# A change to a kernel

A Trainium2 kernel in raw Bass. Each change is traced through the code before it is run; then its result is given, and at the end why.

## The inputs

The reference program's inputs, by name, type and shape:

~~~text
L0_attn_tokens: float32 [1, 2048, 128]
L0_attn_wq: float32 [8, 128, 64]
L0_attn_wk: float32 [8, 128, 64]
L0_attn_wv: float32 [8, 128, 64]
L0_attn_wo: float32 [8, 64, 128]
L0_attn_w_lr: float32 [128, 2]
L0_attn_w_target: float32 [128, 128]
L0_attn_w_gates: float32 [128, 8]
L0_attn_rms_w: float32 [128]
L0_ffn_Wg: float32 [128, 16]
L0_ffn_W1: float32 [16, 128, 256]
L0_ffn_b1: float32 [16, 256]
L0_ffn_W11: float32 [16, 128, 256]
L0_ffn_b11: float32 [16, 256]
L0_ffn_W2: float32 [16, 256, 128]
L0_ffn_b2: float32 [16, 128]
L0_ffn_Ws1: float32 [128, 512]
L0_ffn_bs1: float32 [512]
L0_ffn_Ws11: float32 [128, 512]
L0_ffn_bs11: float32 [512]
L0_ffn_Ws2: float32 [512, 128]
L0_ffn_bs2: float32 [128]
~~~

## The kernel

This version passes the check below. Parts that the changes do not touch are left out, as marked.

~~~python
import concourse.bass as bass
from concourse import mybir
from contextlib import ExitStack
def attention_moe_layer(nc, tokens, wq, wk, wv, wo, w_gates, rms_w, Wg, W1, b1, W11, b11, W2, b2,
                        Ws1, bs1, Ws11, bs11, Ws2, bs2, out):
    f32, f32r, bf16 = mybir.dt.float32, mybir.dt.float32r, mybir.dt.bfloat16
    i32, u32 = mybir.dt.int32, mybir.dt.uint32
    ALU, ACT, X = mybir.AluOpType, mybir.ActivationFunctionType, mybir.AxisListType.X
    P = 128
    N, D = tokens.shape[1], tokens.shape[2]
    HEADS, DH = wq.shape[0], wq.shape[2]
    E, H = W1.shape[0], W1.shape[2]
    HS = Ws1.shape[1]
    NT = N // P
    PAIRS = HEADS // 2
    BANK = 512
    BT = BANK // P
    NC = N // BANK
    TOPK = 2
    UP = 2 * H
    HB = H // P
    SB = HS // P
    SLOT_TILES = TOPK * N // P + E
    SLOTS = SLOT_TILES * P
    ROUND = 4
    ROUNDS = SLOT_TILES // ROUND + 1
    IDS = 8
    RMS_EPS = 2.0 ** -23
    LN_EPS = 1e-5
    SCALE = DH ** -0.5
    MASKED = -1e30
    ORDER = list(range(0, NT, 2)) + list(reversed(range(1, NT, 2)))
    chunks = [[(c, min(BANK, (t + 1) * P - c * BANK)) for c in range(t // BT + 1)] for t in ORDER]
    GROUPS = 2 * sum(len(c) for c in chunks)
    PROJECTIONS = 3 * NC
    FILLS = GROUPS + PROJECTIONS
    KQ_FILLS = PROJECTIONS - NC
    FREED = FILLS - NC
    RING = 4
    K, Q, V = range(3)
# ... lines 41 to 44 left out
    def group_end(s, h):
        return first[s, h] + len(chunks[s])
# ... lines 47 to 49 left out
    NORM_ORDER = sorted(range(NC), key=lambda c: max(s for s in range(NT) if ORDER[s] // BT == c))
# ... lines 51 to 70 left out
    START = [("project", w, 0, c, 0) for c in range(NC) for w in (K, Q)] + [("project", V, 0, c, 0) for c in range(NC)]
    fork = min(project_at)
    HEAD = [x for s in range(fork) for x in step_units(s, False)]
    MORE = [x for s in range(fork, NT + 3) for x in step_units(s, True)]
    LAST = [x for s in range(fork, NT + 3) for x in step_units(s, False)] + [("turn_x", 0, 0, c, 0) for c in (n0, n1)]
    def numbered(units, stages):
        return {x: n for n, x in enumerate(x for x in units if x[0] in stages)}
# ... lines 78 to 82 left out
    def started(*unit):
        return unit, start_fill_of[unit], start_fill_of[unit]
# ... lines 85 to 87 left out
    with ctx:
        def sb(name, shape, dt, stack=ctx):
            return stack.enter_context(nc.sbuf_tensor(name, shape, dt))
        def sem(name):
            return ctx.enter_context(nc.semaphore(name))
# ... lines 93 to 105 left out
        ident_b = sb("ident_b", [P, P], bf16)
        mask_b = sb("mask_b", [P, P], bf16)
        stat = sb("stat", [P, 4, NT], f32)
        bias_e = sb("bias_e", [E, UP + D], f32)
        bias_r = sb("bias_r", [E, UP + D], f32)
        bias_s = sb("bias_s", [E, 3, UP + D], bf16)
        bias_rows = sb("bias_rows", [3, E * (UP + D)], bf16)
        bs_col = sb("bs_col", [P, 2, SB], f32)
        bs2_all = sb("bs2_all", [P, D], f32)
        ones3 = sb("ones3", [3, P], bf16)
# ... lines 116 to 138 left out
        moe = ExitStack()
        xT = sb("xT", [P, N], f32, moe)
        w_up = sb("w_up", [P, E, UP], f32, moe)
# ... lines 142 to 153 left out
        before = sb("before", [P, E * NT + 1], f32, moe)
# ... lines 155 to 161 left out
        slot = sb("slot", [P, TOPK, NT], u32, moe)
# ... lines 163 to 165 left out
        exp_i = sb("exp_i", [1, ROUNDS * IDS], i32, moe)
        gat = sb("gat", [P, 4, NT], f32, moe)
        sil_s = sb("sil_s", [P, 2, BANK], f32, moe)
        act_s = sb("act_s", [P, 2, SB, BANK], f32, moe)
        xg = sb("xg", [P, 2, D + 1], f32, moe)
        row_all = sb("row_all", [P, SLOT_TILES], i32, moe)
        row_now = sb("row_now", [P, 2], u32, moe)
        xgT = sb("xgT", [P, 2, P], f32, moe)
        sil = sb("sil", [P, 2, H], f32, moe)
        hid = sb("hid", [P, 2, H], f32, moe)
        hidT = sb("hidT", [P, 2, H], f32, moe)
        y_sb = sb("y_sb", [P, 2, D], f32, moe)
        yg = act_s[:, :, :, :].rearrange("p k m (j d) -> p k (m j) d", d=D)
        moe.close()
        x_sorted = nc.dram_tensor("x_sorted", (SLOTS, D + 1), f32, kind="Internal").ap()
        y_rows = nc.dram_tensor("y_rows", (TOPK * N + SLOTS, D), f32, kind="Internal").ap()
        def bank(name):
            return ctx.enter_context(nc.psum_tensor(name, [P, BANK], f32))
        ps_s = [bank(f"ps_s{i}") for i in range(RING)]
        ps_t = [bank(f"ps_t{i}") for i in range(2)]
        ps_o = [bank(f"ps_o{i}") for i in range(2)]
        def up_bank(n, a):
            return ((ps_s[1], ps_s[2]), (ps_s[3], ps_o[1]))[n % 2][a]
        def logit_bank(c):
            return ps_t[1] if c == n3 else ps_s[0]
        def x_bank(i):
            return ps_t[0] if i == NC - 1 else ps_s[NC - 1 - i]
        x_in = [sem(f"x_in{c}") for c in range(NC)]
        start_w, w_in, wo_in, gw_in = sem("start_w"), sem("w_in"), sem("wo_in"), sem("gw_in")
        moe_in, shw_in, bias_in, brow_in = sem("moe_in"), sem("shw_in"), sem("bias_in"), sem("brow_in")
        out_done = sem("out_done")
        zero_set, zfill, consts, ident_set = sem("zero_set"), sem("zfill"), sem("consts"), sem("ident_set")
        pool_step = sem("pool_step")
        dve_step, act_step = sem("dve_step"), sem("act_step")
        bias_split = sem("bias_split")
        ms_ready, std_ready, rms_ready, xn_ready, xnT_ready, tT_ready = (sem(n) for n in (
            "ms_ready", "std_ready", "rms_ready", "xn_ready", "xnT_ready", "tT_ready"))
        z_ready, ez_ready, gate_ready = sem("z_ready"), sem("ez_ready"), sem("gate_ready")
# ... lines 204 to 212 left out
        routed_ready, count_psum, slots_ready, expert_ready = (sem(n) for n in (
            "routed_ready", "count_psum", "slots_ready", "expert_ready"))
        scattered, rows_ready = sem("scattered"), sem("rows_ready")
        shared_set = sem("shared_set")
        row_noted, row_set, sent = sem("row_noted"), sem("row_set"), sem("sent")
        yg_in = [sem(f"yg_in{c}") for c in range(NC)]
        up_s, sil_done, act_done, down_s, shared_done = (sem(n) for n in (
            "up_s", "sil_done", "act_done", "down_s", "shared_done"))
        xg_in = [sem(f"xg_in{b}") for b in range(2)]
        y_out = [sem(f"y_out{b}") for b in range(2)]
        xgT_psum, xgT_ready, up_e, sil_e, hid_e = (sem(n) for n in (
            "xgT_psum", "xgT_ready", "up_e", "sil_e", "hid_e"))
        hidT_psum, hidT_ready, down_e, y_ready = (sem(n) for n in (
            "hidT_psum", "hidT_ready", "down_e", "y_ready"))
        fin_var, fin_std, fin_ready = sem("fin_var"), sem("fin_std"), sem("fin_ready")
        def loaded(n, b):
            return (n + (2 - b)) * 8
        def expert_slots(engine, slot):
            slot(0, -1, up=False, turn_hidden=False, down=False)
            slot(0, 0, turn_hidden=False, down=False)
            slot(0, 1, down=False)
            slot(0, 2)
            slot(0, 3)
            with engine.Fori(1, ROUNDS - 2) as r:
                for j in range(ROUND):
                    slot(r, j)
            slot(ROUNDS - 2, 0)
            slot(ROUNDS - 2, 1)
            slot(ROUNDS - 2, 2)
            slot(ROUNDS - 2, 3, turn_next=False)
            slot(ROUNDS - 1, 0, up=False, turn_next=False)
            slot(ROUNDS - 1, 1, up=False, turn_next=False, turn_hidden=False)
        ONE = 1
        block = ctx.enter_context(nc.Block())
        @block.sync
        def _(sp):
# ... lines 249 to 261 left out
            sp.dma_start(wv_sb[:, :].rearrange("d (h e) -> d h e", h=HEADS),
                         wv.rearrange("h d e -> d h e")).then_inc(w_in, 16)
            sp.dma_start(wo_sb[:, :, :], wo.rearrange("(n a) e d -> (a e) n d", a=2)).then_inc(wo_in, 16)
            sp.dma_start(bias_e[:, 0:H], b1).then_inc(bias_in, 16)
            sp.dma_start(bias_e[:, H:UP], b11).then_inc(bias_in, 16)
            sp.dma_start(bias_e[:, UP:], b2).then_inc(bias_in, 16)
            with nc.allow_non_contiguous_dma("a column of biases on each partition, 1 KB"):
                sp.dma_start(bs_col[:, 0, :], bs1.rearrange("(m p) -> p m", p=P)).then_inc(shw_in, 16)
                sp.dma_start(bs_col[:, 1, :], bs11.rearrange("(m p) -> p m", p=P)).then_inc(shw_in, 16)
# ... lines 271 to 274 left out
            def k_across(unit, highs, frees):
                c = unit[3]
                cols = slice(c * BANK, (c + 1) * BANK)
                for k_part, part_ready, count in ((k_h, high, highs + 1), (k_l, freed, frees + 1)):
                    sp.wait_ge(part_ready, count)
                    for h in range(2):
                        rows, other = slice(h * DH, (h + 1) * DH), slice((1 - h) * DH, (2 - h) * DH)
                        sp.dma_start(k_part[h][other, cols].bitcast(f32),
                                     k_part[h][rows, cols].bitcast(f32)).then_inc(k_twice, 16)
            for x in START:
                if x[1] == K:
# ... lines 286 to 295 left out
            with nc.allow_non_contiguous_dma("one number of each row, 24 KB"):
                sp.dma_start(x_sorted.rearrange("(n p) d -> p n d", p=P)[:, :, D].bitcast(i32),
                             empty_row[:, :]).then_inc(zfill, 16)
            sp.wait_ge(bias_split, 5)
            for k in range(3):
                sp.dma_start(bias_rows[k:k + 1, :].rearrange("a (e n) -> a e n", e=E),
                             bias_s[:, k, :]).then_inc(brow_in, 16)
            sp.wait_ge(freed, ONE + KQ_FILLS + (PAIRS - 1) * FREED + GROUPS)
            sp.dma_start(w_up[:, :, 0:H], W1.rearrange("e d h -> d e h")).then_inc(moe_in, 16)
            sp.dma_start(w_up[:, :, H:], W11.rearrange("e d h -> d e h")).then_inc(moe_in, 16)
            sp.dma_start(w_down[:, :, :, :], W2.rearrange("e (m p) d -> p e m d", p=P)).then_inc(moe_in, 16)
            sp.wait_ge(scattered, 16 * TOPK * NT)
            for b in range(2):
                sp.dma_start(xg[:, b, :], x_sorted[b * P:(b + 1) * P, :]).then_inc(xg_in[b], 16)
            with sp.Fori(1, SLOT_TILES // 2) as i:
                for b in range(2):
                    sp.wait_ge(xgT_psum, i * 2 + (b - 1))
                    sp.wait_ge(row_noted, i * 2 + (b - 1))
                    sp.dma_start(xg[:, b, :], x_sorted[bass.ds(i * (2 * P) + b * P, P), :]).then_inc(xg_in[b], 16)
            for b in range(2):
                sp.wait_ge(y_out[b], 16 * (SLOT_TILES // 2))
            for c in range(NC):
                for k in range(TOPK):
# ... lines 319 to 327 left out
        def _(pool):
            nc.gpsimd.memset(ident[:, :], 0.0).then_inc(pool_step, 1)
            nc.gpsimd.memset(mask_b[:, :], 0.0).then_inc(pool_step, 1)
            nc.gpsimd.memset(tri_b[:, :], 1.0).then_inc(pool_step, 1)
            nc.gpsimd.memset(ones_b[:, :], 1.0).then_inc(consts, 1)
            nc.gpsimd.memset(ones3[:, :], 1.0).then_inc(consts, 1)
            nc.gpsimd.memset(zeros[:, :], 0.0).then_inc(zero_set, 1)
# ... lines 335 to 347 left out
            nc.gpsimd.affine_select(out=tri_b[:, :], in_=tri_b[:, :], compare_op=ALU.is_gt, fill=0.0,
                                    base=0, pattern=[[1, P]], channel_multiplier=-1).then_inc(consts, 1)
            pool.wait_ge(w_in, 48)
            pool.wait_ge(wo_in, 16)
            def project_weights(p):
                for n, w in enumerate((wk_sb, wq_sb)):
                    nc.gpsimd.tensor_copy(wkq_p[:, n, :].rearrange("d (a e) -> d a e", a=2),
                                          w[:, bass.ds(p * 2, 2), :]).then_inc(pair_w, 1)
            def out_weights(p):
                nc.gpsimd.tensor_copy(wo_p[:, :], wo_sb[:, bass.ds(p, 1), :]
                                      .rearrange("d a e -> d (a e)")).then_inc(pair_wo, 1)
            out_weights(0)
            pool.wait_ge(bias_in, 48)
            splits = [0]
            def split(ins):
                splits[0] += 1
                ins.then_inc(bias_split, 1)
                pool.wait_ge(bias_split, splits[0])
            split(nc.gpsimd.tensor_copy(bias_s[:, 0, :], bias_e[:, :]))
            split(nc.gpsimd.tensor_tensor(bias_r[:, :], bias_e[:, :], bias_s[:, 0, :], ALU.subtract))
            split(nc.gpsimd.tensor_copy(bias_s[:, 1, :], bias_r[:, :]))
            split(nc.gpsimd.tensor_tensor(bias_e[:, :], bias_r[:, :], bias_s[:, 1, :], ALU.subtract))
            split(nc.gpsimd.tensor_copy(bias_s[:, 2, :], bias_e[:, :]))
            with pool.Fori(1, PAIRS) as p:
                pool.wait_ge(fill, (p - 1) * FILLS + PROJECTIONS)
                project_weights(p)
                pool.wait_ge(wo_done, p * NT + ONE)
                out_weights(p)
            pool.wait_ge(acc_done, ONE + PAIRS * NT)
            nc.gpsimd.iota(ie[:, :, :], pattern=[[0, NT], [1, E]], base=0, channel_multiplier=0,
                           allow_small_or_imprecise_dtypes=True).then_inc(pool_step, 1)
            nc.gpsimd.iota(it[:, :, :, :], pattern=[[ROUND, ROUNDS], [1, IDS], [0, E]], base=-2, channel_multiplier=0,
                           allow_small_or_imprecise_dtypes=True).then_inc(pool_step, 1)
            nc.gpsimd.iota(rows[:, :, :, D].bitcast(i32), pattern=[[N, TOPK], [P, NT]], base=0,
                           channel_multiplier=1).then_inc(pool_step, 1)
            nc.gpsimd.memset(counts[:, 0:1], 0.0).then_inc(pool_step, 1)
            nc.gpsimd.memset(ones_row[:, :], 1.0).then_inc(pool_step, 1)
            pool.wait_ge(shw_in, 16 * 6)
            for i, c in enumerate(NORM_ORDER):
                cols = slice(c * BT, (c + 1) * BT)
                pool.wait_ge(x1_ready, BT * (i + 1))
                nc.gpsimd.tensor_tensor(shared[:, cols, :], rows[:, 0, cols, 0:D],
                                        bs2_all[:, :].unsqueeze(1).to_broadcast([P, BT, D]), ALU.add).then_inc(shared_set, 1)
# ... lines 391 to 399 left out
            def send(n, b):
                pool.wait_ge(row_noted, n + 1)
                nc.gpsimd.tensor_copy(row_now[:, b:b + 1], row_all[:, bass.ds(n, 1)]).then_inc(row_set, 1)
                pool.wait_ge(row_set, n + 1)
                pool.wait_ge(y_ready, n + 1)
                pool.sem_inc(sent, 1)
                nc.gpsimd.indirect_dma_start(
                    out=y_rows, out_offset=bass.IndirectOffsetOnAxis(ap=row_now[:, b:b + 1], axis=0),
                    in_=y_sb[:, b, :], in_offset=None).then_inc(y_out[b], 16)
# ... lines 409 to 415 left out
        def _(act):
# ... lines 417 to 447 left out
            def norm(stage, c):
                i, cols = NORM_ORDER.index(c), slice(c * BT, (c + 1) * BT)
                if stage == "stats":
                    act.wait_ge(var_ready, i + 1)
                    nc.scalar.activation(rstd[:, 0, cols], rstd[:, 1, cols], ACT.Sqrt).then_inc(ln_std, 1)
                elif stage == "turn_x":
                    act.wait_ge(x1T_psum, i + 1)
                    nc.scalar.activation(xT[:, c * BANK:(c + 1) * BANK], x_bank(i)[:, :], ACT.Copy).then_inc(x1T_ready, 1)
                else:
                    act.wait_ge(x1_ready, BT * (i + 1))
                    nc.scalar.activation(rows[:, 1, cols, 0:D], rows[:, 0, cols, 0:D], ACT.Copy).then_inc(rows_ready, 1)
            with act.Fori(0, PAIRS) as p:
                def exps(s, h):
                    w = (ORDER[s] + 1) * P
                    row = slice(2 * s + h, 2 * s + h + 1)
                    act.wait_ge(row_max, p * (2 * NT) + (2 * s + h + 1))
                    nc.scalar.activation(probs[s % 2][h][:, 0:w], probs[s % 2][h][:, 0:w], ACT.Exp,
                                         bias=nmax[:, row], scale=SCALE,
                                         accum_out=rsum[:, row]).then_inc(exp_done, 1)
                def move(s, h, c, w):
                    g = first[s, h] + c
                    if g % 2 == 0:
                        if s >= 2:
                            act.wait_ge(pv_done, p * NT + (ONE + s - 1))
                        act.wait_ge(turned, p * GROUPS + (ONE + g + 1))
                        nc.scalar.activation(
                            probsT[s % 2][h][:, c * BT:c * BT + w // P, :].rearrange("p n i -> p (n i)"),
                            ps_t[0][:, 0:w], ACT.Copy).then_inc(moved0, 1)
                def unload(s):
                    act.wait_ge(pv_done, p * NT + (ONE + s + 1))
                    act.wait_ge(wo_done, p * NT + (ONE + max(s - 1, 0)))
                    for h in range(2):
                        rows = slice(h * DH, (h + 1) * DH)
                        nc.scalar.activation(outT[s % 2][h][rows, :], ps_o[s % 2][rows, 0:P], ACT.Copy).then_inc(out_ready, 1)
# ... lines 482 to 503 left out
            norm("norm", n3)
            act.wait_ge(shw_in, 16 * 6)
            act.wait_ge(acc_done, ONE + PAIRS * NT)
            for n in range(NC * SB):
                m = n % SB
                act.wait_ge(up_s, n + 1)
                if n >= 2:
                    act.wait_ge(act_done, n - 1)
                nc.scalar.activation(sil_s[:, n % 2, :], up_bank(n, 0)[:, :], ACT.Silu,
                                     bias=bs_col[:, 0, m:m + 1]).then_inc(sil_done, 1)
            def expert_slot(r, j, up=True, turn_next=True, turn_hidden=True, down=True):
                n, b, o = r * ROUND + j, j % 2, 1 - j % 2
                if up:
                    act.wait_ge(up_e, n + 1)
                    nc.scalar.activation(sil[:, b, :], ps_s[b][:, 0:H], ACT.Silu).then_inc(sil_e, 1)
                if turn_next:
                    act.wait_ge(xgT_psum, n + 2)
                    nc.scalar.activation(xgT[:, o, :], ps_t[o][:, 0:P], ACT.Copy).then_inc(xgT_ready, 1)
                if down:
                    if not isinstance(n, int) or n >= 4:
                        act.wait_ge(y_out[b], loaded(n - 4, b))
                    act.wait_ge(down_e, n - 1)
                    nc.scalar.activation(y_sb[:, b, :], ps_o[b][:, 0:D], ACT.Copy).then_inc(y_ready, 1)
            expert_slots(act, expert_slot)
            act.wait_ge(gexp, 1)
            nc.scalar.activation(gat[:, 1, :], gat[:, 0, :], ACT.Exp).then_inc(gexp, 1)
            for c in range(NC):
                cols = slice(c * BT, (c + 1) * BT)
                act.wait_ge(fin_var, c + 1)
                nc.scalar.activation(rstd[:, 0, cols], rstd[:, 1, cols], ACT.Sqrt).then_inc(fin_std, 1)
        @block.vector
        def _(dve):
            steps = [0]
            def link(ins):
                steps[0] += 1
                ins.then_inc(dve_step, 1)
                dve.wait_ge(dve_step, steps[0])
            def project(unit, n, highs):
                _, w, _, c, _ = unit
                if w != V:
                    dve.wait_ge(high, highs + 1)
                    cols = slice(c * BANK, (c + 1) * BANK)
                    for h in range(2):
                        rows = slice(h * DH, (h + 1) * DH)
                        free = slice((1 - h) * DH, (2 - h) * DH)
                        low = (k_l[h][rows, cols], q_hl[h][free, cols])[w]
                        ins = nc.vector.tensor_tensor(low, ps_s[n % RING][rows, :],
                                                      (k_h, q_hl)[w][h][rows, cols].bitcast(f32), ALU.subtract)
                    ins.then_inc(freed, 1)
# ... lines 553 to 578 left out
            def statistics(src, tiles):
                for t in tiles:
                    ins = nc.vector.bn_stats(bn[:, t, :], src(t))
                link(ins)
                for t in tiles:
                    ins = nc.vector.bn_aggr(mv[:, t, :], bn[:, t, :])
                link(ins)
            def norm(stage, c):
                i, tiles, cols = NORM_ORDER.index(c), range(c * BT, (c + 1) * BT), slice(c * BT, (c + 1) * BT)
                if stage == "stats":
                    dve.wait_ge(acc_done, (PAIRS - 1) * NT + ONE + summed[c])
                    statistics(lambda t: x_acc[:, t, :], tiles)
                    nc.vector.tensor_scalar(rstd[:, 1, cols], mv[:, cols, 1], LN_EPS, None, ALU.add).then_inc(var_ready, 1)
                else:
                    dve.wait_ge(ln_std, i + 1)
                    link(nc.vector.reciprocal(rstd[:, 1, cols], rstd[:, 0, cols]))
                    for t in tiles:
                        nc.vector.tensor_scalar(rows[:, 0, t, 0:D], x_acc[:, t, :], mv[:, t, 0:1], rstd[:, 1, t:t + 1],
                                                ALU.subtract, ALU.mult).then_inc(x1_ready, 1)
            def largest_logits(chunks, bank):
                tiles = range(min(chunks) * BT, (max(chunks) + 1) * BT)
                cols = slice(tiles[0], tiles[-1] + 1)
                dve.wait_ge(lg_psum, NORM_ORDER.index(chunks[-1]) + 1)
                link(nc.vector.tensor_copy(logits[:, cols, :].rearrange("p n e -> p (n e)"),
                                           bank[:, tiles[0] * E:(tiles[-1] + 1) * E]))
                for t in tiles:
                    ins = nc.vector.max(top8[:, t, :], logits[:, t, :])
                link(ins)
                for t in tiles:
                    ins = nc.vector.max_index(idx8[:, t, :], top8[:, t, :], logits[:, t, :])
                link(ins)
            LINKS = 5 * NT
            with dve.Fori(0, PAIRS) as p:
                count = [0]
                def link_in(ins):
                    count[0] += 1
                    ins.then_inc(loop_step, 1)
                    dve.wait_ge(loop_step, p * LINKS + count[0])
                def scores(s, h, c, w, n):
                    if c == 0 and s >= 2:
                        dve.wait_ge(turned, p * GROUPS + (ONE + group_end(s - 2, h)))
                    dve.wait_ge(fill, p * FILLS + (PROJECTIONS + n + 1))
                    nc.vector.tensor_scalar(
                        probs[s % 2][h][:, c * BANK:c * BANK + w], ps_s[n % RING][:, 0:w], 1.0, None,
                        ALU.mult, ALU.max, accum_out=cmax[:, h, c:c + 1]).then_inc(freed, 1)
                    if c == len(chunks[s]) - 1:
                        row = slice(2 * s + h, 2 * s + h + 1)
                        dve.wait_ge(freed, p * FREED + (KQ_FILLS + n + 1 + ONE))
                        link_in(nc.vector.tensor_reduce(nmax[:, row], cmax[:, h, 0:c + 1], X, ALU.max, negate=True))
                        nc.vector.tensor_scalar(nmax[:, row], nmax[:, row], SCALE, None, ALU.mult).then_inc(row_max, 1)
                def move(s, h, c, w):
                    g = first[s, h] + c
                    if g % 2 == 1:
                        if s >= 2:
                            dve.wait_ge(pv_done, p * NT + (ONE + s - 1))
                        dve.wait_ge(turned, p * GROUPS + (ONE + g + 1))
                        nc.vector.tensor_copy(
                            probsT[s % 2][h][:, c * BT:c * BT + w // P, :].rearrange("p n i -> p (n i)"),
                            ps_t[1][:, 0:w]).then_inc(moved1, 1)
# ... lines 638 to 687 left out
            def shared_act(n):
                m = n % SB
                dve.wait_ge(sil_done, n + 1)
                if n // SB >= 2 and m == 0:
                    dve.wait_ge(down_s, n // SB - 1)
                nc.vector.scalar_tensor_tensor(out=act_s[:, n // SB % 2, m, :], in0=up_bank(n, 1)[:, :],
                                               scalar=bs_col[:, 1, m:m + 1], in1=sil_s[:, n % 2, :],
                                               op0=ALU.add, op1=ALU.mult).then_inc(act_done, 1)
# ... lines 696 to 722 left out
            def shared_add(i):
                c = NORM_ORDER[i]
                dve.wait_ge(down_s, i + 1)
                sh = shared[:, c * BT:(c + 1) * BT, :].rearrange("p n d -> p (n d)")
                nc.vector.tensor_tensor(sh, ps_t[i % 2][:, :], sh, ALU.add).then_inc(shared_done, 1)
            for n in range(2, NC * SB):
                shared_act(n)
# ... lines 730 to 733 left out
                if n == 2 * SB + 1:
                    link(nc.vector.tensor_reduce(exp_f[:, :], past[:, :, :], X, ALU.add))
                    link(nc.vector.tensor_scalar(exp_f[:, :], exp_f[:, :], float(E - 1), None, ALU.min))
                    nc.vector.tensor_copy(exp_i[:, :], exp_f[:, :]).then_inc(expert_ready, 1)
                if n % SB == SB - 1 and n >= SB:
                    shared_add(n // SB - 1)
            shared_add(NC - 1)
            def expert_slot(r, j, up=True, turn_next=True, turn_hidden=True, down=True):
                n, b, o = r * ROUND + j, j % 2, 1 - j % 2
                if turn_hidden:
                    dve.wait_ge(hidT_psum, n)
                    nc.vector.tensor_copy(hidT[:, o, :], ps_s[2 + o][:, 0:H]).then_inc(hidT_ready, 1)
                if turn_next:
                    dve.wait_ge(xg_in[o], loaded(n + 1, o))
                    nc.vector.tensor_copy(row_all[:, bass.ds(n + 1, 1)],
                                          xg[:, o, D:D + 1].bitcast(i32)).then_inc(row_noted, 1)
                if up:
                    dve.wait_ge(sil_e, n + 1)
                    nc.vector.tensor_tensor(hid[:, b, :], ps_s[b][:, H:UP], sil[:, b, :], ALU.mult).then_inc(hid_e, 1)
            expert_slots(dve, expert_slot)
            dve.wait_ge(gexp, 2)
            link(nc.vector.tensor_scalar(gat[:, 2, :], gat[:, 1, :], 1.0, None, ALU.add))
            link(nc.vector.reciprocal(gat[:, 2, :], gat[:, 2, :]))
            link(nc.vector.tensor_tensor(gat[:, 3, :], gat[:, 1, :], gat[:, 2, :], ALU.mult))
            for c in range(NC):
# ... lines 759 to 767 left out
                statistics(lambda t: shared[:, t, :], tiles)
                nc.vector.tensor_scalar(rstd[:, 1, cols], mv[:, cols, 1], LN_EPS, None, ALU.add).then_inc(fin_var, 1)
                dve.wait_ge(fin_std, c + 1)
                link(nc.vector.reciprocal(rstd[:, 1, cols], rstd[:, 0, cols]))
# ... lines 772 to 775 left out
        def _(pe):
            def turn(dst, src):
                return nc.tensor.transpose(dst, src, ident[:, :])
            def project(unit, n, q):
                _, w, _, c, _ = unit
                if w == V:
                    for j in range(BT):
                        t = c * BT + j
                        mm = nc.tensor.matmul(ps_s[n % RING][:, j * P:(j + 1) * P], tT[:, t * P:(t + 1) * P],
                                              wv_sb[:, bass.ds(q * P, P)], start=True, stop=True)
                else:
                    mm = nc.tensor.matmul(ps_s[n % RING][:, :], wkq_p[:, w, :],
                                          tT[:, c * BANK:(c + 1) * BANK], start=True, stop=True)
                mm.then_inc(fill, 1)
            def project_start(w, c):
                x = ("project", w, 0, c, 0)
                n = start_fill_of[x]
                if n >= RING:
                    pe.wait_ge(freed, ONE + n - RING + 1)
                project(x, n, 0)
# ... lines 796 to 835 left out
                def free_bank(n):
                    if n < RING:
                        pe.wait_ge(v_ready, p * NC + (n + 1))
                    else:
                        pe.wait_ge(freed, p * FREED + (ONE + KQ_FILLS + n - RING + 1))
# ... lines 841 to 854 left out
                def turn_probs(s, h, c, w):
                    g = first[s, h] + c
                    if c == 0:
                        pe.wait_ge(exp_done, p * (2 * NT) + (2 * s + h + 1))
                    pe.wait_ge((moved0, moved1)[g % 2], p * (GROUPS // 2) + (ONE + g // 2))
                    for j in range(w // P):
                        at = c * BANK + j * P
                        mm = turn(ps_t[g % 2][:, j * P:(j + 1) * P], probs[s % 2][h][:, at:at + P])
                    mm.then_inc(turned, 1)
# ... lines 864 to 879 left out
                def times_wo(s):
                    pe.wait_ge(out_ready, p * (2 * NT) + (ONE + 2 * s + 2))
                    if s == 0:
                        pe.wait_ge(pair_wo, p + 1)
                    for h in range(2):
                        mm = nc.tensor.matmul(ps_o[s % 2][:, P + h * D:P + (h + 1) * D], outT[s % 2][h][:, :], wo_p[:, :],
                                              start=True, stop=True)
                    mm.then_inc(wo_done, 1)
# ... lines 888 to 910 left out
            def shared_up(n):
                c, m = NORM_ORDER[n // SB], n % SB
                if n >= 2:
                    pe.wait_ge(act_done, n - 1)
                for a in range(2):
                    mm = nc.tensor.matmul(up_bank(n, a)[:, :], ws_up[:, a, m * P:(m + 1) * P],
                                          xT[:, c * BANK:(c + 1) * BANK], start=True, stop=True)
                mm.then_inc(up_s, 1)
            def shared_down(i):
                pe.wait_ge(act_done, SB * (i + 1))
                if i >= 2:
                    pe.wait_ge(shared_done, i - 1)
                for j in range(BT):
                    for m in range(SB):
                        mm = nc.tensor.matmul(ps_t[i % 2][:, j * P:(j + 1) * P],
                                              act_s[:, i % 2, m, j * P:(j + 1) * P], ws_down[:, m, :],
                                              start=(m == 0), stop=(m == SB - 1))
                mm.then_inc(down_s, 1)
# ... lines 929 to 940 left out
            nc.tensor.matmul(ps_s[0][:, NT * E:2 * NT * E], ones_b[:, :], routed[:, :],
                             start=True, stop=True).then_inc(count_psum, 1)
            for n in range(1, NC * SB):
                shared_up(n)
                if n % SB == SB - 1 and n >= SB:
                    shared_down(n // SB - 1)
            shared_down(NC - 1)
            pe.wait_ge(moe_in, 48)
            pe.wait_ge(brow_in, 48)
            pe.wait_ge(expert_ready, 1)
            pe.wait_ge(shared_done, NC)
            regs = [pe.alloc_register(f"expert{k}") for k in range(IDS)]
            experts = []
            def load_experts(r):
                pe.load(regs, exp_i[0:1, bass.ds(r * IDS, IDS)])
            load_experts(0)
            def expert_slot(r, j, up=True, turn_next=True, turn_hidden=True, down=True):
                n, b, o = r * ROUND + j, j % 2, 1 - j % 2
                start = isinstance(n, int) and n < 2
                if j == 0:
                    experts[:] = [pe.snap(r, min_val=0, max_val=E - 1) for r in regs[:ROUND + 2]]
                if up:
                    e = experts[j + 2]
                    pe.wait_ge(xgT_ready, n + 1)
                    if not start:
                        pe.wait_ge(hid_e, n - 1)
                    nc.tensor.matmul(ps_s[b][:, :], ones3[:, :], bias_rows[:, bass.ds(e * (UP + D), UP)],
                                     start=True, stop=False)
                    nc.tensor.matmul(ps_s[b][:, :], xgT[:, b, :],
                                     w_up[:, bass.ds(e, 1), :].rearrange("p a n -> p (a n)"),
                                     start=False, stop=True).then_inc(up_e, 1)
                    if j == 0:
                        load_experts(r + 1)
                if turn_hidden:
                    pe.wait_ge(hid_e, n)
                    if not isinstance(n, int) or n >= 3:
                        pe.wait_ge(hidT_ready, n - 2)
                    for m in range(HB):
                        mm = turn(ps_s[2 + o][:, m * P:(m + 1) * P], hid[:, o, m * P:(m + 1) * P])
                    mm.then_inc(hidT_psum, 1)
                if turn_next:
                    pe.wait_ge(xg_in[o], loaded(n + 1, o))
                    if not isinstance(n, int) or n >= 1:
                        pe.wait_ge(xgT_ready, n)
                    turn(ps_t[o][:, 0:P], xg[:, o, 0:D]).then_inc(xgT_psum, 1)
                if down:
                    e = experts[j]
                    pe.wait_ge(hidT_ready, n - 1)
                    if not isinstance(n, int) or n >= 4:
                        pe.wait_ge(y_ready, n - 3)
                    y = ps_o[b][:, 0:D]
                    nc.tensor.matmul(y, ones3[:, :], bias_rows[:, bass.ds(e * (UP + D) + UP, D)],
                                     start=True, stop=False)
                    for m in range(HB):
                        mm = nc.tensor.matmul(y, hidT[:, b, m * P:(m + 1) * P],
                                              w_down[:, bass.ds(e, 1), m, :].rearrange("p a n -> p (a n)"),
                                              start=False, stop=(m == HB - 1))
                    mm.then_inc(down_e, 1)
            expert_slots(pe, expert_slot)
_INS = ['L0_attn_tokens', 'L0_attn_wq', 'L0_attn_wk', 'L0_attn_wv', 'L0_attn_wo', 'L0_attn_w_gates', 'L0_attn_rms_w',
        'L0_ffn_Wg', 'L0_ffn_W1', 'L0_ffn_b1', 'L0_ffn_W11', 'L0_ffn_b11', 'L0_ffn_W2', 'L0_ffn_b2',
        'L0_ffn_Ws1', 'L0_ffn_bs1', 'L0_ffn_Ws11', 'L0_ffn_bs11', 'L0_ffn_Ws2', 'L0_ffn_bs2']
def kernel(**inputs):
# ... lines 1004 to 1009 left out
    for name in _INS:
# ... lines 1011 to 1013 left out
        aps[short] = nc.dram_tensor(f"in_{name}", a.shape, _mybir.dt.from_np(a.dtype), kind="ExternalInput").ap()
    aps["out"] = nc.dram_tensor("out_0", (1, 2048, 128), _mybir.dt.float32, kind="ExternalOutput").ap()
# ... lines 1016 to 1019 left out
~~~

## The check

Each version is built for the chip and then run in the instruction-level simulator with its race detector on. The run must end, and the outputs must be finite and agree with the reference within bounds. A version can fail by a data race, a semaphore race, a deadlock, NaN or inf, wrong values, a read of memory that it has not written, or a refusal by the build. The simulator fills memory that was never written with NaN and refuses most reads of bytes that still belong to an earlier tile. The race detector takes semaphore waits and drains, with what follows from them, as order. Queue order serves between TensorE's matmuls and transposes, except in the row-tile case below; on another engine it does not order a compute instruction's write after an earlier compute instruction's read, whatever the distance. It also counts as data races, when nothing orders them, two engines on one PSUM bank and 32-partition quadrant, reads included; two matmuls from different row tiles of one tiling mode into one bank and quadrant; and two Pool instructions in which different Q7 cores both read or both write the same 16 partitions, the cores being counted from each operand's start partition. A wait on an engine's compute instruction covers its earlier compute instructions. Most reads of SBUF or PSUM bytes last written under another tensor's name are refused, padding included.

## Change 1, to the kernel above

~~~diff
--- before.py
+++ after.py
@@ -106,10 +106,11 @@
         ident_b = sb("ident_b", [P, P], bf16)
         mask_b = sb("mask_b", [P, P], bf16)
         stat = sb("stat", [P, 4, NT], f32)
-        bias_e = sb("bias_e", [E, UP + D], f32)
-        bias_r = sb("bias_r", [E, UP + D], f32)
-        bias_s = sb("bias_s", [E, 3, UP + D], bf16)
-        bias_rows = sb("bias_rows", [3, E * (UP + D)], bf16)
+        b2_e = sb("b2_e", [E, D], f32)
+        b2_r = sb("b2_r", [E, D], f32)
+        b2_s = sb("b2_s", [E, 3, D], bf16)
+        b2_rows = sb("b2_rows", [3, E * D], bf16)
+        b_col = sb("b_col", [P, E, UP // P], f32)
         bs_col = sb("bs_col", [P, 2, SB], f32)
         bs2_all = sb("bs2_all", [P, D], f32)
         ones3 = sb("ones3", [3, P], bf16)
@@ -167,13 +168,13 @@
         gat = sb("gat", [P, 4, NT], f32, moe)
         sil_s = sb("sil_s", [P, 2, BANK], f32, moe)
         act_s = sb("act_s", [P, 2, SB, BANK], f32, moe)
-        xg = sb("xg", [P, 2, D + 1], f32, moe)
+        w_now = sb("w_now", [P, 2, UP + UP // P], f32, moe)
+        xg = sb("xg", [P, ROUND, D + 1], f32, moe)
         row_all = sb("row_all", [P, SLOT_TILES], i32, moe)
         row_now = sb("row_now", [P, 2], u32, moe)
         xgT = sb("xgT", [P, 2, P], f32, moe)
         sil = sb("sil", [P, 2, H], f32, moe)
         hid = sb("hid", [P, 2, H], f32, moe)
-        hidT = sb("hidT", [P, 2, H], f32, moe)
         y_sb = sb("y_sb", [P, 2, D], f32, moe)
         yg = act_s[:, :, :, :].rearrange("p k m (j d) -> p k (m j) d", d=D)
         moe.close()
@@ -197,7 +198,7 @@
         zero_set, zfill, consts, ident_set = sem("zero_set"), sem("zfill"), sem("consts"), sem("ident_set")
         pool_step = sem("pool_step")
         dve_step, act_step = sem("dve_step"), sem("act_step")
-        bias_split = sem("bias_split")
+        bias_split, bcol_in = sem("bias_split"), sem("bcol_in")
         ms_ready, std_ready, rms_ready, xn_ready, xnT_ready, tT_ready = (sem(n) for n in (
             "ms_ready", "std_ready", "rms_ready", "xn_ready", "xnT_ready", "tT_ready"))
         z_ready, ez_ready, gate_ready = sem("z_ready"), sem("ez_ready"), sem("gate_ready")
@@ -218,30 +219,26 @@
         yg_in = [sem(f"yg_in{c}") for c in range(NC)]
         up_s, sil_done, act_done, down_s, shared_done = (sem(n) for n in (
             "up_s", "sil_done", "act_done", "down_s", "shared_done"))
-        xg_in = [sem(f"xg_in{b}") for b in range(2)]
+        xg_in = [sem(f"xg_in{b}") for b in range(ROUND)]
+        w_ready = sem("w_ready")
         y_out = [sem(f"y_out{b}") for b in range(2)]
         xgT_psum, xgT_ready, up_e, sil_e, hid_e = (sem(n) for n in (
             "xgT_psum", "xgT_ready", "up_e", "sil_e", "hid_e"))
-        hidT_psum, hidT_ready, down_e, y_ready = (sem(n) for n in (
-            "hidT_psum", "hidT_ready", "down_e", "y_ready"))
+        down_e, y_ready = sem("down_e"), sem("y_ready")
         fin_var, fin_std, fin_ready = sem("fin_var"), sem("fin_std"), sem("fin_ready")
-        def loaded(n, b):
-            return (n + (2 - b)) * 8
+        def by_dma(n, b, buffers):
+            return (n + (buffers - b)) * (16 // buffers)
         def expert_slots(engine, slot):
-            slot(0, -1, up=False, turn_hidden=False, down=False)
-            slot(0, 0, turn_hidden=False, down=False)
-            slot(0, 1, down=False)
-            slot(0, 2)
-            slot(0, 3)
+            slot(0, -1, up=False, down=False)
+            slot(0, 0, down=False)
+            for j in range(1, ROUND):
+                slot(0, j)
             with engine.Fori(1, ROUNDS - 2) as r:
                 for j in range(ROUND):
                     slot(r, j)
-            slot(ROUNDS - 2, 0)
-            slot(ROUNDS - 2, 1)
-            slot(ROUNDS - 2, 2)
-            slot(ROUNDS - 2, 3, turn_next=False)
-            slot(ROUNDS - 1, 0, up=False, turn_next=False)
-            slot(ROUNDS - 1, 1, up=False, turn_next=False, turn_hidden=False)
+            for j in range(ROUND):
+                slot(ROUNDS - 2, j, next=j < ROUND - 1)
+            slot(ROUNDS - 1, 0, up=False, next=False)
         ONE = 1
         block = ctx.enter_context(nc.Block())
         @block.sync
@@ -262,9 +259,12 @@
             sp.dma_start(wv_sb[:, :].rearrange("d (h e) -> d h e", h=HEADS),
                          wv.rearrange("h d e -> d h e")).then_inc(w_in, 16)
             sp.dma_start(wo_sb[:, :, :], wo.rearrange("(n a) e d -> (a e) n d", a=2)).then_inc(wo_in, 16)
-            sp.dma_start(bias_e[:, 0:H], b1).then_inc(bias_in, 16)
-            sp.dma_start(bias_e[:, H:UP], b11).then_inc(bias_in, 16)
-            sp.dma_start(bias_e[:, UP:], b2).then_inc(bias_in, 16)
+            sp.dma_start(b2_e[:, :], b2).then_inc(bias_in, 16)
+            with nc.allow_non_contiguous_dma("a column of biases of each block of hidden values, 16 KB"):
+                for a, b in enumerate((b1, b11)):
+                    for e in range(E):
+                        sp.dma_start(b_col[:, e, a * HB:(a + 1) * HB],
+                                     b[e].rearrange("(m p) -> p m", p=P)).then_inc(bcol_in, 16)
             with nc.allow_non_contiguous_dma("a column of biases on each partition, 1 KB"):
                 sp.dma_start(bs_col[:, 0, :], bs1.rearrange("(m p) -> p m", p=P)).then_inc(shw_in, 16)
                 sp.dma_start(bs_col[:, 1, :], bs11.rearrange("(m p) -> p m", p=P)).then_inc(shw_in, 16)
@@ -298,20 +298,20 @@
                              empty_row[:, :]).then_inc(zfill, 16)
             sp.wait_ge(bias_split, 5)
             for k in range(3):
-                sp.dma_start(bias_rows[k:k + 1, :].rearrange("a (e n) -> a e n", e=E),
-                             bias_s[:, k, :]).then_inc(brow_in, 16)
+                sp.dma_start(b2_rows[k:k + 1, :].rearrange("a (e n) -> a e n", e=E),
+                             b2_s[:, k, :]).then_inc(brow_in, 16)
             sp.wait_ge(freed, ONE + KQ_FILLS + (PAIRS - 1) * FREED + GROUPS)
             sp.dma_start(w_up[:, :, 0:H], W1.rearrange("e d h -> d e h")).then_inc(moe_in, 16)
-            sp.dma_start(w_up[:, :, H:], W11.rearrange("e d h -> d e h")).then_inc(moe_in, 16)
+            sp.dma_start(w_up[:, :, H:UP], W11.rearrange("e d h -> d e h")).then_inc(moe_in, 16)
             sp.dma_start(w_down[:, :, :, :], W2.rearrange("e (m p) d -> p e m d", p=P)).then_inc(moe_in, 16)
             sp.wait_ge(scattered, 16 * TOPK * NT)
-            for b in range(2):
+            for b in range(ROUND):
                 sp.dma_start(xg[:, b, :], x_sorted[b * P:(b + 1) * P, :]).then_inc(xg_in[b], 16)
-            with sp.Fori(1, SLOT_TILES // 2) as i:
-                for b in range(2):
-                    sp.wait_ge(xgT_psum, i * 2 + (b - 1))
-                    sp.wait_ge(row_noted, i * 2 + (b - 1))
-                    sp.dma_start(xg[:, b, :], x_sorted[bass.ds(i * (2 * P) + b * P, P), :]).then_inc(xg_in[b], 16)
+            with sp.Fori(1, SLOT_TILES // ROUND) as r:
+                for b in range(ROUND):
+                    sp.wait_ge(xgT_psum, r * ROUND + (b + 1 - ROUND))
+                    sp.wait_ge(row_noted, r * ROUND + (b + 1 - ROUND))
+                    sp.dma_start(xg[:, b, :], x_sorted[bass.ds(r * (ROUND * P) + b * P, P), :]).then_inc(xg_in[b], 16)
             for b in range(2):
                 sp.wait_ge(y_out[b], 16 * (SLOT_TILES // 2))
             for c in range(NC):
@@ -357,17 +357,17 @@
                 nc.gpsimd.tensor_copy(wo_p[:, :], wo_sb[:, bass.ds(p, 1), :]
                                       .rearrange("d a e -> d (a e)")).then_inc(pair_wo, 1)
             out_weights(0)
-            pool.wait_ge(bias_in, 48)
+            pool.wait_ge(bias_in, 16)
             splits = [0]
             def split(ins):
                 splits[0] += 1
                 ins.then_inc(bias_split, 1)
                 pool.wait_ge(bias_split, splits[0])
-            split(nc.gpsimd.tensor_copy(bias_s[:, 0, :], bias_e[:, :]))
-            split(nc.gpsimd.tensor_tensor(bias_r[:, :], bias_e[:, :], bias_s[:, 0, :], ALU.subtract))
-            split(nc.gpsimd.tensor_copy(bias_s[:, 1, :], bias_r[:, :]))
-            split(nc.gpsimd.tensor_tensor(bias_e[:, :], bias_r[:, :], bias_s[:, 1, :], ALU.subtract))
-            split(nc.gpsimd.tensor_copy(bias_s[:, 2, :], bias_e[:, :]))
+            split(nc.gpsimd.tensor_copy(b2_s[:, 0, :], b2_e[:, :]))
+            split(nc.gpsimd.tensor_tensor(b2_r[:, :], b2_e[:, :], b2_s[:, 0, :], ALU.subtract))
+            split(nc.gpsimd.tensor_copy(b2_s[:, 1, :], b2_r[:, :]))
+            split(nc.gpsimd.tensor_tensor(b2_e[:, :], b2_r[:, :], b2_s[:, 1, :], ALU.subtract))
+            split(nc.gpsimd.tensor_copy(b2_s[:, 2, :], b2_e[:, :]))
             with pool.Fori(1, PAIRS) as p:
                 pool.wait_ge(fill, (p - 1) * FILLS + PROJECTIONS)
                 project_weights(p)
@@ -511,19 +511,22 @@
                     act.wait_ge(act_done, n - 1)
                 nc.scalar.activation(sil_s[:, n % 2, :], up_bank(n, 0)[:, :], ACT.Silu,
                                      bias=bs_col[:, 0, m:m + 1]).then_inc(sil_done, 1)
-            def expert_slot(r, j, up=True, turn_next=True, turn_hidden=True, down=True):
+            def expert_slot(r, j, up=True, next=True, down=True):
                 n, b, o = r * ROUND + j, j % 2, 1 - j % 2
+                if next:
+                    act.wait_ge(xgT_psum, n + 2)
+                    nc.scalar.activation(xgT[:, o, :], ps_t[o][:, 0:P], ACT.Copy).then_inc(xgT_ready, 1)
                 if up:
                     act.wait_ge(up_e, n + 1)
-                    nc.scalar.activation(sil[:, b, :], ps_s[b][:, 0:H], ACT.Silu).then_inc(sil_e, 1)
-                if turn_next:
-                    act.wait_ge(xgT_psum, n + 2)
-                    nc.scalar.activation(xgT[:, o, :], ps_t[o][:, 0:P], ACT.Copy).then_inc(xgT_ready, 1)
+                    for m in range(HB):
+                        cols = slice(m * P, (m + 1) * P)
+                        nc.scalar.activation(sil[:, b, cols], ps_s[j][:, cols], ACT.Silu,
+                                             bias=w_now[:, b, UP + m:UP + m + 1]).then_inc(sil_e, 1)
                 if down:
-                    if not isinstance(n, int) or n >= 4:
-                        act.wait_ge(y_out[b], loaded(n - 4, b))
-                    act.wait_ge(down_e, n - 1)
-                    nc.scalar.activation(y_sb[:, b, :], ps_o[b][:, 0:D], ACT.Copy).then_inc(y_ready, 1)
+                    if not isinstance(n, int) or n >= 3:
+                        act.wait_ge(y_out[o], by_dma(n - 3, o, 2))
+                    act.wait_ge(down_e, n)
+                    nc.scalar.activation(y_sb[:, o, :], ps_o[o][:, 0:D], ACT.Copy).then_inc(y_ready, 1)
             expert_slots(act, expert_slot)
             act.wait_ge(gexp, 1)
             nc.scalar.activation(gat[:, 1, :], gat[:, 0, :], ACT.Exp).then_inc(gexp, 1)
@@ -738,18 +741,40 @@
                 if n % SB == SB - 1 and n >= SB:
                     shared_add(n // SB - 1)
             shared_add(NC - 1)
-            def expert_slot(r, j, up=True, turn_next=True, turn_hidden=True, down=True):
+            dve.wait_ge(bcol_in, 16 * 2 * E)
+            dve.wait_ge(moe_in, 48)
+            regs = [dve.alloc_register(f"expert_up{k}") for k in range(IDS)]
+            experts = []
+            def load_experts(r):
+                dve.load(regs, exp_i[0:1, bass.ds(r * IDS, IDS)])
+            dve.wait_ge(expert_ready, 1)
+            load_experts(0)
+            def expert_slot(r, j, up=True, next=True, down=True):
                 n, b, o = r * ROUND + j, j % 2, 1 - j % 2
-                if turn_hidden:
-                    dve.wait_ge(hidT_psum, n)
-                    nc.vector.tensor_copy(hidT[:, o, :], ps_s[2 + o][:, 0:H]).then_inc(hidT_ready, 1)
-                if turn_next:
-                    dve.wait_ge(xg_in[o], loaded(n + 1, o))
+                if j == -1 or (j == 0 and not (isinstance(r, int) and r == 0)):
+                    experts[:] = [dve.snap(reg, min_val=0, max_val=E - 1) for reg in regs[:ROUND + 3]]
+                if next:
+                    if not isinstance(n, int) or n >= 1:
+                        dve.wait_ge(up_e, n)
+                    e = experts[j + 3]
+                    nc.vector.tensor_copy(w_now[:, o, 0:UP], w_up[:, bass.ds(e, 1), :].rearrange("p a n -> p (a n)"))
+                    nc.vector.tensor_copy(w_now[:, o, UP:], b_col[:, bass.ds(e, 1), :]
+                                          .rearrange("p a n -> p (a n)")).then_inc(w_ready, 1)
+                    x = (j + 1) % ROUND
+                    dve.wait_ge(xg_in[x], by_dma(n + 1, x, ROUND))
                     nc.vector.tensor_copy(row_all[:, bass.ds(n + 1, 1)],
-                                          xg[:, o, D:D + 1].bitcast(i32)).then_inc(row_noted, 1)
+                                          xg[:, x, D:D + 1].bitcast(i32)).then_inc(row_noted, 1)
                 if up:
-                    dve.wait_ge(sil_e, n + 1)
-                    nc.vector.tensor_tensor(hid[:, b, :], ps_s[b][:, H:UP], sil[:, b, :], ALU.mult).then_inc(hid_e, 1)
+                    for m in range(HB):
+                        dve.wait_ge(sil_e, n * HB + (m + 1))
+                        cols = slice(m * P, (m + 1) * P)
+                        ins = nc.vector.scalar_tensor_tensor(
+                            out=hid[:, b, cols], in0=ps_s[j][:, H + m * P:H + (m + 1) * P],
+                            scalar=w_now[:, b, UP + HB + m:UP + HB + m + 1], in1=sil[:, b, cols],
+                            op0=ALU.add, op1=ALU.mult)
+                    ins.then_inc(hid_e, 1)
+                    if j == 0:
+                        load_experts(r + 1)
             expert_slots(dve, expert_slot)
             dve.wait_ge(gexp, 2)
             link(nc.vector.tensor_scalar(gat[:, 2, :], gat[:, 1, :], 1.0, None, ALU.add))
@@ -954,45 +979,36 @@
             def load_experts(r):
                 pe.load(regs, exp_i[0:1, bass.ds(r * IDS, IDS)])
             load_experts(0)
-            def expert_slot(r, j, up=True, turn_next=True, turn_hidden=True, down=True):
+            def expert_slot(r, j, up=True, next=True, down=True):
                 n, b, o = r * ROUND + j, j % 2, 1 - j % 2
-                start = isinstance(n, int) and n < 2
                 if j == 0:
-                    experts[:] = [pe.snap(r, min_val=0, max_val=E - 1) for r in regs[:ROUND + 2]]
+                    experts[:] = [pe.snap(reg, min_val=0, max_val=E - 1) for reg in regs[:ROUND + 1]]
+                if next:
+                    x = (j + 1) % ROUND
+                    pe.wait_ge(xg_in[x], by_dma(n + 1, x, ROUND))
+                    if not isinstance(n, int) or n >= 1:
+                        pe.wait_ge(xgT_ready, n)
+                    turn(ps_t[o][:, 0:P], xg[:, x, 0:D]).then_inc(xgT_psum, 1)
                 if up:
-                    e = experts[j + 2]
                     pe.wait_ge(xgT_ready, n + 1)
-                    if not start:
-                        pe.wait_ge(hid_e, n - 1)
-                    nc.tensor.matmul(ps_s[b][:, :], ones3[:, :], bias_rows[:, bass.ds(e * (UP + D), UP)],
-                                     start=True, stop=False)
-                    nc.tensor.matmul(ps_s[b][:, :], xgT[:, b, :],
-                                     w_up[:, bass.ds(e, 1), :].rearrange("p a n -> p (a n)"),
-                                     start=False, stop=True).then_inc(up_e, 1)
+                    pe.wait_ge(w_ready, n + 1)
+                    if not isinstance(n, int) or n >= ROUND:
+                        pe.wait_ge(hid_e, n + (1 - ROUND))
+                    for m in range(UP // P):
+                        cols = slice(m * P, (m + 1) * P)
+                        mm = nc.tensor.matmul(ps_s[j][:, cols], w_now[:, b, cols], xgT[:, b, :], start=True, stop=True)
+                    mm.then_inc(up_e, 1)
                     if j == 0:
                         load_experts(r + 1)
-                if turn_hidden:
+                if down:
+                    e = experts[j + 1]
                     pe.wait_ge(hid_e, n)
                     if not isinstance(n, int) or n >= 3:
-                        pe.wait_ge(hidT_ready, n - 2)
+                        pe.wait_ge(y_ready, n - 2)
+                    y = ps_o[o][:, 0:D]
+                    nc.tensor.matmul(y, ones3[:, :], b2_rows[:, bass.ds(e * D, D)], start=True, stop=False)
                     for m in range(HB):
-                        mm = turn(ps_s[2 + o][:, m * P:(m + 1) * P], hid[:, o, m * P:(m + 1) * P])
-                    mm.then_inc(hidT_psum, 1)
-                if turn_next:
-                    pe.wait_ge(xg_in[o], loaded(n + 1, o))
-                    if not isinstance(n, int) or n >= 1:
-                        pe.wait_ge(xgT_ready, n)
-                    turn(ps_t[o][:, 0:P], xg[:, o, 0:D]).then_inc(xgT_psum, 1)
-                if down:
-                    e = experts[j]
-                    pe.wait_ge(hidT_ready, n - 1)
-                    if not isinstance(n, int) or n >= 4:
-                        pe.wait_ge(y_ready, n - 3)
-                    y = ps_o[b][:, 0:D]
-                    nc.tensor.matmul(y, ones3[:, :], bias_rows[:, bass.ds(e * (UP + D) + UP, D)],
-                                     start=True, stop=False)
-                    for m in range(HB):
-                        mm = nc.tensor.matmul(y, hidT[:, b, m * P:(m + 1) * P],
+                        mm = nc.tensor.matmul(y, hid[:, o, m * P:(m + 1) * P],
                                               w_down[:, bass.ds(e, 1), m, :].rearrange("p a n -> p (a n)"),
                                               start=False, stop=(m == HB - 1))
                     mm.then_inc(down_e, 1)
~~~

### Trace

1. The diff in order, without judgement.
 - SBUF: `bias_e/bias_r/bias_s/bias_rows` become `b2_e/b2_r/b2_s/b2_rows`, which hold b2 only. `b_col` [P, E, 4] is new. In the `moe` stack, `w_now` [P, 2, 516] is new, `xg` goes from 2 to 4 buffers, and `hidT` is removed.
 - Semaphores: `bcol_in` and `w_ready` are added, `xg_in` grows to 4, `hidT_psum` and `hidT_ready` go.
 - `loaded` becomes `by_dma`; `expert_slots` loses one pipeline stage.
 - SP: one b2 load, 2E `b_col` loads, a ring of four `xg` buffers.
 - Pool: the wait on `bias_in` is 16, and the splits use b2 names.
 - ACT: `xgT` copy first, then HB Silu instructions on `ps_s[j]`, then the copy of slot n-1's y.
 - DVE: expert registers, copies into `w_now`, HB `scalar_tensor_tensor` on `ps_s[j]`.
 - PE: transposed up projection into `ps_s[j]`, down of slot n-1 straight from `hid`.

2. Shapes. `(1, 2048, 128)` gives N = 2048 and D = 128. The old `ps_s[b][:, :]` bias matmul had UP columns, so UP = 512, H = 256, HB = 2 and UP // P = 4. `L0_ffn_W1` [16, 128, 256] gives E = 16, SLOT_TILES = 48 and ROUNDS = 13. Space: the bias buffers fall from 29440 to 6144 bytes per partition including `b_col`; `w_now` adds 4128, `xg` adds 1032, `hidT` gives back 2048. The total shrinks, so space closes.

3. Do the expert indices still point at the right slot? `it` has base -2 and step ROUND, so `exp_i[r*8+k]` is for slot 4r+k-2. DVE needs slot n+1 = 4r+j+1, hence k = j+3: j = -1 uses 2, j = 3 uses 6, inside `regs[:ROUND + 3]`. PE's down needs slot n-1, k = j+1, at most 4, inside `regs[:ROUND + 1]`. `load_experts(r + 1)` follows the snaps of each round; the last loads round 12, within ROUNDS·IDS. These indices are right.

4. The `xg` ring. `by_dma(n + 1, x, 4)` for slot 4q+x is (4q+4)·4 = 16(q+1). Slot 0 waits 16, slot 4 waits 32, slot 39 waits 160. SP refills buffer b in round r after `xgT_psum` and `row_noted` reach 4r+b-3, which is the count after slot 4(r-1)+b. At r = 1, b = 0 that is 1; at r = 9, b = 3 it is 36. Both readers are covered. For `y_out`, `by_dma(n-3, o, 2)` at n = 3, o = 0 is 16, the first transfer from that buffer. These counts agree.

5. Can the pipeline stop? PE's up of slot n needs `xgT_ready` n+1 and `w_ready` n+1, both from slot n-1's `next` on ACT and DVE. DVE's `next` in slot n needs `up_e` n, from PE's up of slot n-1, which needs only `w_ready` n. PE's down in slot n needs `hid_e` n, produced in DVE's slot n-1. In the final `slot(ROUNDS - 1, 0, up=False, next=False)`, n = 48 and down handles slot 47. No cycle appears.

6. Is `sil[:, b]` free when ACT rewrites it in slot n? The last reader is DVE's slot n-2, so `hid_e` n-1 is needed. ACT's down in slot n-1 waited `down_e` n-1, and that PE instruction had waited `hid_e` n-1. The same chain frees `hid[:, b]` through `sil_e`: DVE's write in slot n follows the PE read of slot n-2.

7. Can ACT and DVE be in one PSUM bank together in slot n? ACT runs, for m = 0 and 1, `nc.scalar.activation(sil[:, b, cols], ps_s[j][:, cols], ACT.Silu, ...).then_inc(sil_e, 1)`. DVE waits `sil_e` at `n * HB + (m + 1)` and then reads `in0=ps_s[j][:, H + m * P:H + (m + 1) * P]`. Take n = 0, j = 0. ACT's m = 0 instruction raises `sil_e` to 1. DVE passes its wait on 1 and reads `ps_s[0]` columns 256 to 383 on all 128 partitions. ACT meanwhile issues its m = 1 Silu, which reads `ps_s[0]` columns 128 to 255 on the same partitions, with no wait between its two instructions. DVE's m = 0 wait needs 1, not 2, so nothing places ACT's m = 1 read before it. Nothing on ACT waits for DVE there either.

8. Do different columns save it? `ps_s[j]` is one [P, 512] fp32 tensor, 2 KiB per partition, one bank. The Trainium skill's PSUM page states that a collision is by bank and 32-partition quadrant, two reads by ScalarE and VectorE at disjoint columns included, and that colliding reads mostly return wrong data. The check counts it as a data race. The old code had one Silu over `ps_s[b][:, 0:H]` and one DVE multiply after `sil_e` n+1, so the two reads were ordered. The split into HB parts with a semaphore step each removes that order. This is a fault in every slot, starting with slot 0.

9. Is `w_now[:, o]` free when DVE rewrites it in slot n? Readers in slot n-1 are PE (closed by `up_e` n), ACT's bias (closed by DVE's `sil_e` waits in slot n-1) and DVE itself, whose `scalar=w_now[:, b, UP + HB + m:...]` reads columns 514 and 515. The copy into `w_now[:, o, UP:]` writes columns 512 to 515. At n = 1 it waits `up_e` 1, which precedes slot 0's Silu and so says nothing about the DVE read. DVE has no wait on `hid_e`. Queue order does not count for a write after an earlier read on this engine, so this is a second unordered pair, from slot 1 on.

10. Other operands. The `w_now` scalar is a [P, 1] fp32 SBUF operand. `in0` is the only PSUM tensor input of the DVE instruction, so it is legal. The four up matmuls each start and stop on their own 128 columns, so clearing the bank's bits loses no accumulation. `b_col` is covered by `dve.wait_ge(bcol_in, 16 * 2 * E)` = 512, one full 16 for each of 32 DMAs. `w_up` is covered by `moe_in` 48 on DVE. PE reads `b2_rows` after `brow_in` 48.

11. Weighing: indices, counts, space and progress all hold up, so build refusal, hang and wrong expert are not expected. The first fault met is ACT's m = 1 read beside DVE's m = 0 read of `ps_s[0]` in slot 0; it lacks any ordering chain whatever the timing. The `w_now` rewrite in slot 1 is of the same class. The forecast is a data race, in the form of a PSUM bank conflict.

Verdict before the run: it fails with a data race (chance of passing: 4 in 100).

### Result

The version failed with a data race.

~~~text
PsumBankConflict: PSUM bank conflict (core 0): DVE READ(ps_s0) and the earlier Activation READ(ps_s0) both use PSUM bank 0, partitions 0-31, and nothing orders them: the earlier instruction is Activation instruction #549 and engine DVE is only synchronized with Activation instructions through #548.
Prior Instruction I-1195 : ACT Activation out=[dt.float32@sil_set+128:[[512, 128], [1, 128]]] in=[dt.float32@ps_s0_set+128:[[512, 128], [1, 128]], dt.float32@w_now_set+513:[[1032, 128], [1, 1]], 1, 0] func=ActivationFunctionType.Silu  update:S[sil_e]++1
Current Instruction I-2901 : DVE TensorScalarPtr wait:S[sil_e]>=1 out=[dt.float32@hid_set:[[512, 128], [1, 128]]] in=[dt.float32@ps_s0_set+256:[[512, 128], [1, 128]], dt.float32@w_now_set+514:[[1032, 128], [1, 1]], dt.float32@sil_set:[[512, 128], [1, 128]]] op0=AluOpType.add reverse0=False op1=AluOpType.mult reverse1=False apply_transpose=False is_tensor_scalar_addr=False is_scalar_tensor_tensor=True is_tensor_tensor_scan=False negate_second_output=False 
~~~

## Trying a fix

Step 7 found this: the prior instruction is ACT's m = 1 Silu on `ps_s0+128`, the current one DVE's m = 0 read at `ps_s0+256` after `sil_e` >= 1. DVE must wait for both Silus. Step 9's unordered `w_now` rewrite also needs a wait on `hid_e`.

~~~diff
--- before.py
+++ after.py
@@ -757,4 +757,5 @@
                     if not isinstance(n, int) or n >= 1:
                         dve.wait_ge(up_e, n)
+                        dve.wait_ge(hid_e, n)
                     e = experts[j + 3]
                     nc.vector.tensor_copy(w_now[:, o, 0:UP], w_up[:, bass.ds(e, 1), :].rearrange("p a n -> p (a n)"))
@@ -766,6 +767,6 @@
                                           xg[:, x, D:D + 1].bitcast(i32)).then_inc(row_noted, 1)
                 if up:
+                    dve.wait_ge(sil_e, n * HB + HB)
                     for m in range(HB):
-                        dve.wait_ge(sil_e, n * HB + (m + 1))
                         cols = slice(m * P, (m + 1) * P)
                         ins = nc.vector.scalar_tensor_tensor(
~~~

In slot n, `sil_e` at n * HB + HB puts both ACT reads of `ps_s[j]` before either DVE read. `hid_e` n closes DVE's scalar reads of slot n-1 before `w_now[:, o]` is rewritten. Both counts come from work that does not need the waiting instruction, so no cycle forms, and no space is added. The remaining risk is an ordering in left-out lines, or a numerical fault, that the early stop hid; the printed chains for `xg`, `hid`, `sil` and `y_sb` hold. Chance of passing: 87 in 100.

The patched version passed the check.

The run confirms the cure: both Silus of a slot now finish before DVE's first read of `ps_s[j]`. The extra `hid_e` wait was not tested alone, so its need rests on step 9's reading of the code and on the check's rule for a write after an earlier read, not on a run; nothing was run on a chip. The patch keeps the change's layout and gives up DVE's m = 0 multiply beside ACT's m = 1 Silu. Gate and linear halves in separate banks would be another place to mend.

## Why change 1 failed

The deciding rule comes from the check's statement: two engines on one PSUM bank and quadrant need an order between them, reads included. A chip would be exposed too: the Trainium skill's PSUM page reports ScalarE and VectorE reads colliding at disjoint columns, with error 1004 and mostly wrong data. The original kernel had one Silu before DVE's single read, which ordered them.

The trace in hindsight. Steps 7 and 8 decided it: the first found the pair of reads, the second supplied the bank rule.

Step 9's second fault was never reported by a run. The first run stopped at the bank conflict, and the patched version carries a wait for it, so no run shows what the code would do without that wait.

Step 5's "only" is too strong, since PE's up of slot n-1 also waits `xgT_ready` at n and, from slot ROUND on, `hid_e`; its finding that no cycle appears stands.

To carry over. When one engine's instruction on a PSUM bank is split into parts with a semaphore step each, check whether another engine, released by an earlier part, can touch the same bank and quadrant while a later part still runs, even at other columns and even if both only read.
